# A change to a kernel

A Trainium2 kernel in raw Bass. Each change is traced through the code before it is run; then its result is given, and at the end why.

## The inputs

From the reference program:

~~~python
kernel_name = 'mk_recurrent_d1_jaxref_r4_9cc255'
~~~

The reference program's inputs, by name, type and shape:

~~~text
L0_attn_u: float32 [8, 1024, 256]
L0_attn_D: float32 [256]
L0_attn_Lambda_re: float32 [64]
L0_attn_Lambda_im: float32 [64]
L0_attn_log_dt: float32 [256]
L0_attn_W_re: float32 [256, 64]
L0_attn_W_im: float32 [256, 64]
L0_ffn_w_gate: float32 [704, 256]
L0_ffn_w_up: float32 [704, 256]
L0_ffn_w_down: float32 [256, 704]
~~~

## The kernel

This version passes the check below. Parts that the changes do not touch are left out, as marked.

~~~python
from contextlib import ExitStack
import numpy as np
import concourse.bass as bass
from concourse import mybir
F32 = mybir.dt.float32
F16 = mybir.dt.float16
BF16 = mybir.dt.bfloat16
U32 = mybir.dt.uint32
I32 = mybir.dt.int32
ALU = mybir.AluOpType
ACT = mybir.ActivationFunctionType
AX_X = mybir.AxisListType.X
AX_XY = mybir.AxisListType.XY
P = 128
SEQS, LSEQ, H = 8, 1024, 256
NT = SEQS * LSEQ // P
NP = NT // 2
BPS = LSEQ // P
TAPS = 128
NS = 64
I = 704
BLK = 16
NB = I // BLK
XB = H // BLK
KT = H // P
NC = 2 * (NB + XB)
RT = (I + P - 1) // P
NC11 = 2 * I // P
JO, JI = 8, 2
FH, FA = 4, 8
C2 = 2
NQ = H // C2
G8 = 8
EPS = 1e-5
TINY = 1e-12
SHRINK = 1.0 + 2.0 ** -22
XS = 2.0 ** 11
CS = 2.0 ** 8
MAGIC = 1.5 * 2.0 ** 23
SQ = 0.15625 * 2.0 ** 22
C0 = 1.375 * 2.0 ** 22
EXPONENT = 0x7F800000
EXP1 = 2.0 ** 23
PARTS = ((0, NQ // 2), (NQ // 2, NQ // 4 * 3), (NQ // 4 * 3, NQ))
class Steps:
    def __init__(self, eng, sem):
        self.eng, self.sem, self.n = eng, sem, 0
    def mark(self, ins):
        ins.then_inc(self.sem, 1)
        self.n = self.n + 1
        return ins
    def settle(self, upto=None):
        self.eng.wait_ge(self.sem, self.n if upto is None else upto)
def after(eng, sem, value):
    if not isinstance(value, int) or value > 0:
        eng.wait_ge(sem, value)
def build(nc, u, u_rev, D, Lre, Lim, logdt, Wre, Wim, wg, wu, wd, out):
    kpad = nc.dram_tensor("kpad", (H, 2, 3 * P), F16)
# ... lines 59 to 61 left out
    with ExitStack() as ctx:
        ctx.enter_context(nc.allow_non_contiguous_dma(reason="a small load of D"))
        def sb(name, shape, dt):
            return ctx.enter_context(nc.sbuf_tensor(name, shape, dt))
        def sem(name):
            return ctx.enter_context(nc.semaphore(name))
# ... lines 68 to 72 left out
        id16 = sb("id16", [P, P], F16)
# ... lines 74 to 79 left out
        def carve(words):
            used[0] += words
            assert used[0] <= 14336
            return work[:, used[0] - words:used[0]]
        hilo = [carve(2 * I).bitcast(F16).rearrange("p (t c) -> p t c", t=2) for _ in range(2)]
        sg = carve(I)
        hT = [carve(I).bitcast(F16).rearrange("p (c t) -> p c t", c=NC11) for _ in range(2)]
        tpl_words = [carve(4 * 2 * P) for _ in range(2)]
        tpl = [words.bitcast(F16).rearrange("p (r c) -> p r c", c=2 * P) for words in tpl_words]
        LATE = used[0]
# ... lines 90 to 93 left out
        xhl = [xhl_words[:, 2 * H * i:2 * H * (i + 1)].bitcast(F16).rearrange("p (t c) -> p t c", t=2) for i in range(2)]
        xT_words = carve(4 * H)
        xT = [xT_words[:, 2 * H * i:2 * H * (i + 1)].bitcast(F16).rearrange("p (t c k) -> p t c k", t=2, c=4) for i in range(2)]
# ... lines 97 to 101 left out
        def small(words):
            su[0] += words
            assert su[0] <= 864
            return sm[:, su[0] - words:su[0]]
        HB, XH = slice(0, 2 * NB), slice(2 * NB, NC)
# ... lines 107 to 113 left out
        ps = ctx.enter_context(nc.psum_tensor("ps", [P, 4096], F32))
        p_gu = ps[:, 0:2 * I]
        p_hT = ps[:, 1536:1536 + I].bitcast(F16).rearrange("p (c t) -> p c t", c=NC11)
        p_hT2 = ps[:, 0:I].bitcast(F16).rearrange("p (c t) -> p c t", c=NC11)
        p_dn2 = ps[:, 3072:3072 + H]
        p_dn = ps[:, 2560:3072].rearrange("p (t h) -> p t h", t=2)
        p_cv = ps[:, 3072:3584].rearrange("p (c t) -> p c t", c=G8)
        rs_p, fl_p = (ps[:, 3584 + NC * i:3584 + NC * i + NC] for i in range(2))
        p_xT = ps[:, 1536:2048].bitcast(F16).rearrange("p (t c k) -> p t c k", t=2, c=4)
        yv = xh[:, :, :, :, :].rearrange("p q a t c -> p (q a t c)").bitcast(F32).rearrange(
            "p (q t c) -> p q t c", q=NQ, t=NT)
        def by_two(tiles):
            return tiles.rearrange("p t (q c) -> p t q c", c=C2)
        def x_part(part, g):
            return xh[:, :, part, bass.ds(g * 4, 4), :].rearrange("p q t c -> p t q c")
# ... lines 129 to 150 left out
        k_pad = sem("k_pad")
        k_zero = sem("k_zero")
        k_split = sem("k_split")
        k_dram = sem("k_dram")
        w_blk = sem("w_blk")
        k_max = sem("k_max")
        k_all = sem("k_all")
# ... lines 158 to 171 left out
        w_ca = sem("w_ca")
# ... lines 173 to 183 left out
        x_n = sem("x_n")
        x_r = sem("x_r")
        x_hl = sem("x_hl")
        x_tp = sem("x_tp")
        x_tc = sem("x_tc")
        t_in = [sem(f"t_in{i}") for i in range(2)]
        cv_h = sem("cv_h")
        cv_e = sem("cv_e")
        gu_p = sem("gu_p")
# ... lines 193 to 200 left out
        hl_v = sem("hl_v")
        hT_p = sem("hT_p")
        hT_a = sem("hT_a")
        dn_p = sem("dn_p")
# ... lines 205 to 213 left out
        RW = RT * H
        WW = 2 * RW + 2 * I
        scr, late = [0], [LATE - 1024]
        def scratch(words):
            scr[0] += words
            assert scr[0] <= LATE - 1024
            return work[:, scr[0] - words:scr[0]]
        def lasting(words):
            late[0] += words
            assert late[0] <= LATE
            return work[:, late[0] - words:late[0]]
# ... lines 225 to 259 left out
        W_MATS = ((0, nbk), (nbk, 2 * nbk), (2 * nbk, WW // BLK))
        W_COLS = (slice(0, RW), slice(RW, 2 * RW), slice(2 * RW, WW))
# ... lines 262 to 268 left out
        def by_block(words, b0, b1):
            sc = wrs[:, b0:b1].rearrange("p (b k) -> p b k", k=1).to_broadcast([P, b1 - b0, BLK])
            return words.rearrange("p (b k) -> p b k", k=BLK), sc
        def part_of(cols, out, part, width, scale):
            q = r_f16[:, cols, :].rearrange("p (t b) k -> p t (b k)", b=width // BLK)
            o = out[:, :, part * width:(part + 1) * width]
            sc = scale[:, cols, :].rearrange("p c (o i) -> p c o i", o=1)
            return q, o, sc.to_broadcast([P, cols.stop - cols.start, JO, JI])
        def columns(x, ch):
            return slice(0 if ch else 2 * NB, NC if x else 2 * NB)
        def pieces(x, ch):
            c = columns(x, ch)
            if not ch:
                return [c]
            middle = NC // 2 if x else NB
            return [slice(0, middle), slice(middle, c.stop)]
        def pieces_before(it):
            return 2 * it + 1 if not isinstance(it, int) or it > 0 else it + 2
        C_GATE, C_FLOOR, C_DOWN, C_CONV, C_ROUND = range(5)
# ... lines 288 to 292 left out
        DOWN_BANK = [512 * b for b in (4, 5, 6, 4, 5)]
# ... lines 294 to 299 left out
        NF = NT // 4
        S_CONV = NP // 4
        PAIRS = (H // G8) // 3
        S_TAIL = S_CONV + 2 * PAIRS
        def groups_before(it):
            return min((it - S_CONV) // 2 * 3 + (it - S_CONV) % 2 * 2, H // G8) if it > S_CONV else 0
        def groups_of(it):
            return groups_before(it + 1) - groups_before(it)
        PEEL = 4
        FIRST = NT // 4 - 2
        OPEN = [min(it for it in range(NP) if groups_before(it + 1) >= q1 * C2 // G8) for q0, q1 in PARTS]
        @block.sync
        def _(sp):
            def load_x(p, par):
                after(sp, x_r, p - 1)
                sp.dma_start(xin[1 - par], u_t[:, bass.ds(p * 2, 2), :]).then_inc(x_in[par], 16)
            sp.dma_start(dt, bass.AP(logdt.tensor, logdt.offset, [[0, P], [1, H]])).then_inc(s_small, 16)
            for m, w in enumerate((Lre, Lim)):
                dst = (lre, lim)[m]
                for half in range(2):
                    sp.dma_start(dst[64 * half:64 * half + 64, :], w.rearrange("(n o) -> n o", o=1)).then_inc(s_small, 16)
            for m, w in enumerate((Wre, Wim)):
                for half in range(2):
                    sp.dma_start(wn[:, m, :, 64 * half:64 * half + 64],
                                 w.rearrange("(t p) n -> p t n", p=P)).then_inc(s_wn, 16)
            sp.wait_ge(s_const, 2)
            sp.dma_start(dk[0:P:FA, :], D.rearrange("(o g) -> o g", g=16)).then_inc(s_d, 16)
            for m, w in enumerate((wg, wu)):
                base = wraw[:, m * RW:(m + 1) * RW].rearrange("p (t k) -> p t k", k=H)
                sp.dma_start(base[:, 0:RT - 1, :], w[0:(RT - 1) * P, :].rearrange("(t p) k -> p t k", p=P)).then_inc(s_w, 16)
                sp.dma_start(base[0:I - (RT - 1) * P, RT - 1, :], w[(RT - 1) * P:I, :]).then_inc(s_w, 16)
            sp.dma_start(wraw[:, 2 * RW:].rearrange("p (t i) -> p t i", t=2),
                         wd.rearrange("(t p) i -> p t i", p=P)).then_inc(s_w, 16)
            for i in range(4):
                sp.dma_start(gbuf[:, 16 * i:16 * i + 16, :], urev[:, 16 * i:16 * i + 16, :]).then_inc(s_xa[i], 16)
            for p in range(2):
                load_x(p, p)
            sp.wait_ge(k_zero, 1)
            for lo in (0, 2 * P - 1):
                w = P - 1 if lo == 0 else P
                sp.dma_start(kpad.ap()[:, :, lo:lo + w].rearrange("(p a) b i -> p (a b) i", p=P),
                             zero.bitcast(F16).rearrange("p (r i) -> p r i", i=P)[:, :, 0:w]).then_inc(k_pad, 16)
            load_x(2, 0)
            sp.dma_start(u_last, u_t[:, NT - 2:NT, :]).then_inc(u_in, 16)
            def store_filter():
                sp.wait_ge(k_split, 2)
                for part, src in enumerate((kh, kl)):
                    for a in range(8):
                        sp.dma_start(
                            bass.AP(kpad, part * 3 * P + P - 1 + 16 * a, [[16 * 6 * P, 16], [6 * P, 16], [1, 16]]),
                            src[a:P:FA, :].rearrange("p (g b) -> p g b", b=16)).then_inc(k_dram, 16)
            def load_t(n, par):
                after(sp, cv_h, n - 1)
                sp.dma_start(tpl[par], bass.AP(kpad, n * (4 * 6 * P), [[1, P], [3 * P, 8], [1, 2 * P]])
                             ).then_inc(t_in[par], 16)
            def copy_input(i):
                rows = LSEQ if i < SEQS - 1 else LSEQ - 2 * P
                sp.dma_start(out[i:i + 1, 0:rows], u[i:i + 1, 0:rows]).then_inc(o_in, 16)
            for it in range(PEEL):
                load_x(it + 3, (it + 1) % 2)
                if it == 2:
                    store_filter()
                copy_input(it)
            for it in range(PEEL, S_CONV):
                load_x(it + 3, (it + 1) % 2)
                copy_input(it)
            sp.wait_ge(k_pad, 32)
            sp.wait_ge(k_dram, 16 * 16)
            sp.wait_ge(w_ca, 13)
            load_t(0, 0)
            sp.wait_ge(x_hl, 2 * S_CONV + 4)
            load_t(1, 1)
            with sp.Fori(0, PAIRS - 1) as q:
                for par in range(2):
                    load_x(q * 2 + (S_CONV + par + 3), 1 - par)
                    for k in range(4 - 2 * par):
                        load_t(q * 6 + (4 * par + k + 2), k % 2)
            for it in range(S_TAIL - 2, NP - 3):
                load_x(it + 3, (it + 1) % 2)
                for n in range(2 * groups_before(it) + 2, min(2 * groups_before(it + 1) + 2, H // 4)):
                    load_t(n, n % 2)
            for n in range(2 * groups_before(NP - 3) + 2, H // 4):
                load_t(n, n % 2)
            for n in range(2):
                sp.wait_ge(f_t, n + 1)
                sp.dma_start(out_t[:, NT - 2 + n:NT - 1 + n, :], gbuf[:, NT - 2 + n:NT - 1 + n, :]).then_inc(f_st, 16)
            sp.wait_ge(f_st, 32)
        @block.gpsimd
        def _(pool):
# ... lines 389 to 401 left out
            def tables(it, x, ch):
                cols = columns(x, ch)
                pool.wait_ge(b6_v, it + 1)
                after(pool, hl_v, it - 1)
                pool.wait_ge(x_hl, it * 2 + 4 if x else 2 * NP)
                if ch:
                    after(pool, p2_v, it - 1)
# ... lines 409 to 427 left out
            def a_low(g):
                pool.wait_ge(a_hi, g + 1)
                nc.gpsimd.tensor_tensor(x_part(1, g), by_two(gbuf[:, 4 * g:4 * g + 4, :]), x_part(0, g), ALU.subtract
                                        ).then_inc(a_lp, 1)
            def gated(n, part):
                q0, q1 = PARTS[part]
                pool.wait_ge(g_a, n * 4 + 4)
                pool.wait_ge(cv_e, q1 * C2 // G8)
                gc = by_two(gbuf[:, 4 * n:4 * n + 4, :])[:, :, q0:q1, :]
                yc = yv[:, q0:q1, 4 * n:4 * n + 4, :].rearrange("p q t c -> p t q c")
                nc.gpsimd.tensor_tensor(gc, gc, yc, ALU.mult).then_inc(f_p, 1)
            def add_out(t0, t1):
                nc.gpsimd.dma_start(out_t[:, t0:t1, :], gbuf[:, t0:t1, :], accum_op=ALU.add).then_inc(f_out, 16)
# ... lines 441 to 470 left out
            for it in range(NP):
                tables(it, it < NP - 2, it >= 1)
                if it < NP - 2:
                    pool.wait_ge(x_hl, 2 * (it + 3))
                else:
                    pool.wait_ge(hl_v, it)
                if it < S_CONV:
                    a_low(it * 2)
# ... lines 479 to 488 left out
        def _(act):
            def a_scale(g):
                for t in range(4):
                    tile = gbuf[:, bass.ds(g * 4 + t, 1), :].rearrange("p o h -> p (o h)")
                    ins = nc.scalar.activation(tile, tile, ACT.Identity, scale=rs_c[:, bass.ds(g * 4 + t, 1)],
                                               bias=nm_c[:, bass.ds(g * 4 + t, 1)])
                ins.then_inc(a_xs, 1)
            def a_high(g, count):
                act.wait_ge(a_xs, count)
                if isinstance(g, int) and g == 0:
                    act.wait_ge(k_max, 1)
                    act.wait_ge(w_ca, 13)
                nc.scalar.activation(x_part(0, g), by_two(gbuf[:, bass.ds(g * 4, 4), :]), ACT.Copy).then_inc(a_hi, 1)
            def x_norm(p, par):
                act.wait_ge(x_in[par], (p - par) * 8 + 16)
                for t in range(2):
                    tile = xin[1 - par][:, t, :]
                    ins = nc.scalar.activation(tile, tile, ACT.Identity, scale=rstd[:, bass.ds(p * 2 + t, 1)],
                                               bias=nmr[:, bass.ds(p * 2 + t, 1)])
                ins.then_inc(x_n, 1)
            def x_copy(p, par):
                act.wait_ge(x_tp, p + 1)
                after(act, gu_p, p * 2 - 2)
                nc.scalar.copy(xT[par], p_xT).then_inc(x_tc, 1)
            def h_copy(n, par, src=p_hT):
                act.wait_ge(hT_p, n + 1)
                after(act, dn_p, n - 1)
                nc.scalar.copy(hT[par], src).then_inc(hT_a, 1)
            def silu_gate(m):
                act.wait_ge(gu_p, m + 1)
                after(act, h_v, m)
                nc.scalar.activation(sg, p_gu[:, 0:I], ACT.Silu, scale=con[:, C_GATE:C_GATE + 1]).then_inc(sg_a, 1)
            def silu_out(n, t, par, src=None):
                act.wait_ge(dn_p, n + 1)
                nc.scalar.activation(gbuf[:, bass.ds(n, 1), :].rearrange("p o h -> p (o h)"),
                                     p_dn[:, t, :] if src is None else src, ACT.Silu,
                                     scale=gsc[par][:, t:t + 1]).then_inc(g_a, 1)
            def square(it, pp, x, ch, n):
                if n == 0:
                    after(act, hl_v, it - 1)
                    after(act, x_hl, it * 2 + 4 if x else 2 * NP)
                c = pieces(x, ch)[n]
                act.wait_ge(v_v, pieces_before(it) + (n + 1))
                nc.scalar.activation(d_bf[:, c], by_blk[pp][:, c], ACT.Square,
                                     scale=float(SQ ** 0.5)).then_inc(sq_a, 1)
            def down_scale(p, par):
                act.wait_ge(p2_v, p + 1)
                after(act, g_a, p * 2 - 2)
                nc.scalar.activation(gsc[par], p2, ACT.Copy, scale=con[:, C_DOWN:C_DOWN + 1]).then_inc(gs_a, 1)
            def y_copy(c8):
                act.wait_ge(cv_h, c8 * 2 + 2)
                nc.scalar.activation(yv[:, bass.ds(c8 * 4, 4), :, :].rearrange("p q t c -> p q c t"),
                                     p_cv.rearrange("p (q c) t -> p q c t", c=C2), ACT.Copy,
                                     scale=con[:, C_CONV:C_CONV + 1]).then_inc(cv_e, 1)
            def step(it, par, x, xt, xn, gu, ch, td, a2=False, cv=0, c0=None, td1=True, first=True):
                if td:
                    h_copy(it * 2 - 4, 0)
                if a2 and first:
                    a_scale(it * 2)
                if gu and first:
                    silu_gate(it * 2)
                square(it, 1 - par, x, ch, 0)
                if ch:
                    square(it, 1 - par, x, ch, 1)
                if td and td1:
                    if a2:
                        after(act, a_lp, it)
                    silu_out(it * 2 - 5, 1, 1 - par)
                if xt:
                    x_copy(it + 1, 1 - par)
                if cv:
                    y_copy(c0)
                if xn:
                    x_norm(it + 3, 1 - par)
                if gu:
                    silu_gate(it * 2 + 1)
                if td:
                    h_copy(it * 2 - 3, 1)
                if a2:
                    if not first:
                        a_scale(it * 2)
                    scaled = it + 7 if isinstance(it, int) and it < 2 else it + (NT // 8 + 1)
                    a_high(it * 2, scaled)
                    a_high(it * 2 + 1, scaled)
                if td:
                    if a2:
                        act.wait_ge(a_lp, it)
                    silu_out(it * 2 - 4, 0, par)
                if ch:
                    down_scale(it - 1, 1 - par)
                if cv == 2:
                    y_copy(c0 + 1)
# ... lines 581 to 587 left out
            for i in range(4):
                act.wait_ge(*((k_row, i + 1) if i < 3 else (k_row4, 1)))
                nc.scalar.activation(kk[:, 8 * i:8 * i + 8, :], uu[:, 8 * i:8 * i + 8, :], ACT.Identity,
                                     bias=phi[:, 3:4]).then_inc(k_turn, 1)
# ... lines 592 to 610 left out
            def weights_out(ns):
                for n in ns:
                    act.wait_ge(w_tr, n + 1)
                    src, dst = w_out[n]
                    nc.scalar.copy(dst, src).then_inc(w_ca, 1)
            def high(m):
                act.wait_ge(w_g, m + 1)
                nc.scalar.copy(gu_hi[m], wraw[:, W_COLS[m]]).then_inc(w_h, 1)
            high(0)
            act.wait_ge(k_pad, 32)
            x_norm(1, 1)
            high(1)
            weights_out(range(0, 6))
            square(-2, 1, True, False, 0)
            weights_out(range(6, 8))
            x_copy(0, 0)
            act.wait_ge(w_g, 3)
            for k in range(2):
                nc.scalar.copy(dn_hi[k], dn_src).then_inc(w_h, 1)
            square(-1, 0, True, False, 0)
            weights_out(range(8, 11))
            x_norm(2, 0)
            act.wait_ge(w_lo, 3)
            silu_gate(0)
            weights_out(range(11, 13))
            x_copy(1, 1)
            for it in range(PEEL):
                step(it, it % 2, True, it >= 1, True, True, it >= 1, it >= 2, a2=True, td1=it >= 3, first=it >= 1)
                if it == 1:
                    for n in range(6, 8):
                        a_scale(2 * n + 1)
            with act.Fori(0, (S_CONV - PEEL) // 2) as q:
                for par in range(2):
                    step(q * 2 + (PEEL + par), par, True, True, True, True, True, True, a2=True)
            act.wait_ge(con_ok, 1)
            with act.Fori(0, PAIRS) as q:
                for par in range(2):
                    step(q * 2 + (S_CONV + par), par, True, True, True, True, True, True, cv=2 - par, c0=q * 3 + 2 * par)
            for it in range(S_TAIL, NP - 2):
                step(it, it % 2, True, True, it < NP - 3, True, True, True, cv=groups_of(it), c0=groups_before(it))
            step(NP - 2, 0, False, True, False, True, True, True)
            step(NP - 1, 1, False, False, False, True, True, True)
            step(NP, 0, False, False, False, False, True, True)
            silu_out(NT - 3, 1, 0)
            for t in range(2):
                h_copy(NT - 2 + t, t, (p_hT, p_hT2)[t])
# ... lines 657 to 659 left out
        def _(dve):
            own = Steps(dve, dve_n)
            V = nc.vector
            def scales(it, pp, x, ch):
                cols = columns(x, ch)
                if x:
                    dve.wait_ge(x_n, it + 3)
                if ch:
                    dve.wait_ge(h_v, it * 2)
                own.mark(V.tensor_reduce(bm[:, cols], by_blk[pp][:, cols], AX_X, ALU.max,
                                         apply_absolute_value=True))
                own.settle()
                own.mark(V.scalar_tensor_tensor(s_[:, cols], bm[:, cols], SHRINK / 6.0, fl[:, cols], ALU.mult, ALU.max))
                own.settle()
                own.mark(V.reciprocal(rs[:, cols], s_[:, cols]))
# ... lines 675 to 692 left out
            def inverse(pp, x, ch, rs=rs):
                own.settle()
                for c in pieces(x, ch):
                    v = by_blk[pp][:, c]
                    sc = rs[:, c].rearrange("p (c k) -> p c k", k=1).to_broadcast([P, c.stop - c.start, BLK])
                    V.tensor_tensor(v, v, sc, ALU.mult).then_inc(v_v, 1)
            def h_largest(it):
                own.settle()
                after(dve, gs_a, it - 1)
                own.mark(V.tensor_reduce(mt, s_[:, HB].rearrange("p (t b) -> p t b", t=2), AX_X, ALU.max))
                own.settle()
                V.tensor_scalar(p2.bitcast(U32), mt.bitcast(U32), EXPONENT, None, ALU.bitwise_and).then_inc(p2_v, 1)
            def h_normalise(it):
                dve.wait_ge(p2_v, it)
                own.mark(V.reciprocal(ti, p2))
                own.settle()
                sh = s_[:, HB].rearrange("p (t b) -> p t b", t=2)
                return V.tensor_tensor(sh, sh, ti.rearrange("p (t o) -> p t o", o=1).to_broadcast([P, 2, NB]), ALU.mult)
            def twice(cols):
                return s_[:, cols].rearrange("p (c i) -> p c i", i=1).to_broadcast([P, cols.stop - cols.start, JI])
            def scale_hi(cols):
                own.settle()
                own.mark(V.tensor_scalar(shi[:, cols, :], twice(cols), XS, None, ALU.mult))
                own.settle()
            def scale_lo(cols):
                own.mark(V.scalar_tensor_tensor(slo[:, cols, :], twice(cols), XS, shi[:, cols, :], ALU.mult, ALU.subtract))
            def round_a(it, pp, n, c):
                dve.wait_ge(sq_a, pieces_before(it) + (n + 1))
                v = by_blk[pp][:, c]
                own.mark(V.scalar_tensor_tensor(v, d_bf[:, c], C0, v, ALU.add, ALU.subtract))
            def round_b(pp, c, seen):
                own.settle(seen)
                return V.scalar_tensor_tensor(r_f16[:, c], d_bf[:, c], C0, by_blk[pp][:, c], ALU.add, ALU.subtract)
            def x_parts(p, par):
                dve.wait_ge(x_r, p + 1)
                after(dve, x_tp, p - 1)
                for part, scale in enumerate((shi, slo)):
                    q, o, sc = part_of(XH, xhl[par], part, H, scale)
                    V.tensor_tensor(o, q, sc, ALU.mult).then_inc(x_hl, 1)
            def x_first(p):
                scales(p - 2, 1 - p, True, False)
                inverse(1 - p, True, False)
            def x_second(p):
                scale_hi(XH)
                scale_lo(XH)
                round_a(p - 2, 1 - p, 0, XH)
                round_b(1 - p, XH, own.n).then_inc(x_r, 1)
                own.settle()
            def h_mult(m, t, par):
                dve.wait_ge(sg_a, m + 1)
                V.tensor_tensor(vb[par][:, I * t:I * t + I], sg, p_gu[:, I:2 * I], ALU.mult).then_inc(h_v, 1)
            def h_parts(p, par, only=(0, 1)):
                own.settle()
                after(dve, hT_p, p * 2 - 2)
                t0, t1 = only[0], only[-1] + 1
                for part, scale in enumerate((shi, slo)):
                    q, o, sc = part_of(slice(NB * t0, NB * t1), hilo[par][:, t0:t1], part, I, scale)
                    ins = V.tensor_tensor(o, q, sc, ALU.mult)
                    own.mark(ins) if part == 0 else ins.then_inc(hl_v, 1)
            own.mark(V.memset(fl[:, XH], TINY))
            own.mark(V.memset(fl[:, HB], 0.0))
# ... lines 754 to 787 left out
            for m, (a, b) in enumerate(W_MATS):
                ins = V.tensor_reduce(mxi[:, m:m + 1], wbm[:, a:b], AX_X, ALU.max)
                own.mark(ins) if m < 2 else ins.then_inc(w_max, 1)
            dve.wait_ge(k_wn, 1)
            V.tensor_copy(wt, ps[:, 0:512].rearrange("p (m h) -> p m h", m=2)).then_inc(k_wt, 1)
            def statistics(i):
                dve.wait_ge(s_xa[i], 16)
                for t in range(NT // 4 * i, NT // 4 * (i + 1)):
                    own.mark(V.bn_stats(stt[:, t * 6:t * 6 + 6], gbuf[:, t, :]))
            def largest_of_rows(made, n, done):
                dve.wait_ge(made, 1)
                own.mark(V.tensor_reduce(mrow[0:n, 0:1], p_row[0:n, :], AX_X, ALU.max))
                own.settle()
                V.tensor_copy(row[0:n, :], mrow[0:n, 0:1].to_broadcast([n, P])).then_inc(done, 1)
# ... lines 802 to 815 left out
            def powers(cols):
                own.mark(V.tensor_scalar(mxo[:, cols], p_all[:, cols], 1e-30, None, ALU.max))
                own.settle()
                own.mark(V.tensor_scalar(mp2[:, cols].bitcast(U32), mxo[:, cols].bitcast(U32), EXPONENT, None,
                                         ALU.bitwise_and))
                own.settle()
                own.mark(V.reciprocal(minv[:, cols], mp2[:, cols]))
# ... lines 823 to 849 left out
            own.mark(V.tensor_copy(rstd[:], ps[:, 0:NT]))
            V.tensor_copy(nmr[:], ps[:, NT:2 * NT]).then_inc(ln_ok, 1)
            dve.wait_ge(k_aw, 1)
            a1 = uu[:, 16:24, :]
# ... lines 854 to 861 left out
            def round_matrix(m):
                v, d = wraw[:, W_COLS[m]], w_d16[m]
                dve.wait_ge(w_sq, m + 1)
                own.settle()
                own.mark(V.scalar_tensor_tensor(v, d, C0, v, ALU.add, ALU.subtract))
                own.settle()
                own.mark(V.scalar_tensor_tensor(v, d, C0, v, ALU.add, ALU.subtract))
                own.settle()
                q, sc = by_block(v, W_MATS[m][0], W_MATS[m][1])
                V.tensor_tensor(q, q, sc, ALU.mult).then_inc(w_g, 1)
            def low(m):
                lo, src, hi = ((gu_lo[0], wraw[:, W_COLS[0]], gu_hi[0]), (gu_lo[1], wraw[:, W_COLS[1]], gu_hi[1]),
                               (dn_lo, dn_src, dn_hi[0]))[m]
                dve.wait_ge(w_h, m + 1)
                V.tensor_tensor(lo, src, hi, ALU.subtract).then_inc(w_lo, 1)
# ... lines 877 to 912 left out
            def step(it, par, x, gu, ch, first=True):
                pp = 1 - par
                cols, parted = columns(x, ch), pieces(x, ch)
                scales_and_largest(it, pp, x, ch)
                inverse(pp, x, ch, rs_p)
                if gu and first:
                    h_mult(it * 2, 0, par)
                for n, c in enumerate(parted):
                    round_a(it, pp, n, c)
                last = round_b(pp, cols, own.n)
                dve.wait_ge(tb_p, it + 1)
                if x:
                    last.then_inc(x_r, 1)
                else:
                    own.mark(last)
                if ch:
                    if x:
                        dve.wait_ge(x_r, it + 3)
                    h_parts(it - 1, pp)
                if x:
                    own.settle()
                    x_parts(it + 2, par)
                if gu:
                    h_mult(it * 2 + 1, 1, par)
# ... lines 937 to 944 left out
            def loop(s0, s1):
                start = own.n
                with dve.Fori(0, (s1 - s0) // 2) as q:
                    for par in range(2):
                        own.n = q * (2 * per_step) + (start + par * per_step)
                        step(q * 2 + (s0 + par), par, True, True, True)
                own.n = start + per_step * (s1 - s0)
# ... lines 952 to 964 left out
            def gate_y(t0, t1):
                dve.wait_ge(g_a, t1)
                gc = by_two(gbuf[:, t0:t1, :])
                return V.tensor_tensor(gc, gc, yv[:, :, t0:t1, :].rearrange("p q t c -> p t q c"), ALU.mult)
# ... lines 969 to 977 left out
        def _(pe):
            T = nc.tensor
            pe.wait_ge(s_wn, 16 * 4)
            pe.wait_ge(k_zero, 1)
            for m in range(2):
                for t in range(2):
                    last = T.transpose(ps[:, 256 * m + 128 * t:256 * m + 128 * t + 128], wn[:, m, t, :], id32)
            last.then_inc(k_wn, 1)
            pe.wait_ge(w_max, 1)
            T.transpose(p_row[0:3, :], mxi[:, 0:3], id32).then_inc(w_row, 1)
# ... lines 988 to 990 left out
            pe.wait_ge(k_wt, 1)
            T.matmul(ps[:, 0:2 * NT], flip, rn_r, start=True, stop=True).then_inc(fl_ok, 1)
            pe.wait_ge(k_af, 1)
            pe.wait_ge(ln_ok, 1)
            f4 = fmat.rearrange("p (b j h) g -> p j b h g", b=16, h=FH)
            for g in range(16):
                for j in range(FH):
                    last = T.matmul(p_k[32 * j:32 * j + 32, 64 * g:64 * g + 64],
                                    amat[:, P * g + 32 * j:P * g + 32 * j + 32], f4[:, j, :, :, g], start=True, stop=True)
            last.then_inc(k_mm, 1)
            def transposed_gate_up(n):
                mat, part, k = n // 4, n // 2 % 2, n % 2
                pe.wait_ge((w_h, w_lo)[part], mat + 1)
                src = (st_hi, st_lo)[part].rearrange("p (m t k c) -> p m t k c", m=2, t=RT, k=KT)
                dst = w_out[n][0]
                for t in range(RT):
                    w = min(P, I - t * P)
                    last = T.transpose(dst[:, t * P:t * P + w], src[0:w, mat, t, k, :], id16[0:w, 0:w])
                last.then_inc(w_tr, 1)
            def transposed_down(n):
                pe.wait_ge(*((w_h, 4) if n < 3 else (w_lo, 3)))
                src, c0, chunks = (sd_hi, 4 * n, NC11) if n < 3 else (sd_lo, 4 * (n - 3), RT)
                dst = ps[:, DOWN_BANK[n]:DOWN_BANK[n] + 512].bitcast(F16).rearrange("p (c h) -> p c h", h=H)
                for c in range(c0, min(c0 + 4, chunks)):
                    for t in range(2):
                        last = T.transpose(dst[:, c - c0, t * P:t * P + P], src[:, t, c * P:c * P + P], id16[:])
                last.then_inc(w_tr, 1)
            for n in range(0, 8):
                if n >= 5:
                    pe.wait_ge(w_ca, n - 4)
                transposed_gate_up(n)
            def x_transpose(p, par):
                pe.wait_ge(x_hl, p * 2 + 2)
                after(pe, x_tc, p)
                after(pe, hT_a, p * 2 - 5)
                for t in range(2):
                    for c in range(4):
                        last = T.transpose(p_xT[:, t, c, :], xhl[par][:, t, c * P:c * P + P], id16[:])
                last.then_inc(x_tp, 1)
            def gate_up(m, t, par, first):
                if first is not None:
                    pe.wait_ge(x_tc, first)
                after(pe, h_v, m)
                spans = [(0, 512), (512, 1024), (1024, 2 * I)]
                todo = [(0, 0), (0, 1), (1, 0), (1, 1), (2, 0), (3, 0)]
                for n, (c, part) in enumerate(todo):
                    for a, b in spans:
                        last = T.matmul(p_gu[:, a:b], xT[par][:, t, c, :], wgu[:, part, c % 2, a:b],
                                        start=(n == 0), stop=(n == len(todo) - 1))
                last.then_inc(gu_p, 1)
            def h_transpose(n, t, par, dst=p_hT, copied=None):
                after(pe, hT_a, n if dst is p_hT else n - 1)
                if copied is not None:
                    pe.wait_ge(x_tc, copied)
                for c in range(NC11):
                    last = T.transpose(dst[:, c, :], hilo[par][:, t, c * P:c * P + P], id16[:])
                last.then_inc(hT_p, 1)
            def down(n, t, dst=None):
                dst = p_dn[:, t, :] if dst is None else dst
                pe.wait_ge(hT_a, n + 1)
                if dst is not p_dn2:
                    after(pe, g_a, n)
                for c in range(NC11):
                    T.matmul(dst, hT[t][:, c, :], wdh[:, c, :], start=(c == 0), stop=False)
                for c in range(RT):
                    last = T.matmul(dst, hT[t][:, c, :], wdl[:, c, :], start=False, stop=(c == RT - 1))
                last.then_inc(dn_p, 1)
            def conv(c8, half):
                pe.wait_ge(t_in[half], c8 * 16 + 16)
                if half == 0:
                    after(pe, cv_e, c8)
                for c in range(4):
                    col = xh[:, (c8 * 4 + half * 2) + c // 2, :, :, c % 2]
                    dst = p_cv[:, 4 * half + c, :]
                    dst1 = dst.rearrange("p (s b) -> p s b", b=BPS)[:, :, 1:BPS]
                    for n, (tp, xp) in enumerate(((0, 0), (0, 1), (1, 0))):
                        T.matmul(dst, tpl[half][:, 2 * c + tp, 0:P], col[:, xp, :],
                                 start=(n == 0), stop=False)
                    for n, (tp, xp) in enumerate(((0, 0), (0, 1), (1, 0))):
                        before = col[:, xp, :].rearrange("p (s b) -> p s b", b=BPS)[:, :, 0:BPS - 1]
                        last = T.matmul(dst1, tpl[half][:, 2 * c + tp, P:2 * P], before, start=False, stop=(n == 2))
                last.then_inc(cv_h, 1)
            def step(it, par, x, gu, td, cv=0):
                if td:
                    pe.wait_ge(hl_v, it - 1)
                    h_transpose(it * 2 - 4, 0, par, copied=min(it + 1, NP))
                if gu:
                    gate_up(it * 2, 0, par, it + 1)
                if x:
                    x_transpose(it + 1, 1 - par)
                if cv:
                    pe.wait_ge(a_lp, NT // 4)
                    conv(groups_before(it), 0)
                if td and it > 2:
                    down(it * 2 - 5, 1)
                if cv:
                    conv(groups_before(it), 1)
                if gu:
                    gate_up(it * 2 + 1, 1, par, None)
                if td:
                    h_transpose(it * 2 - 3, 1, par, copied=it + 2 if x else None)
                if cv == 2:
                    conv(groups_before(it) + 1, 0)
                if td:
                    down(it * 2 - 4, 0)
                if cv == 2:
                    conv(groups_before(it) + 1, 1)
            x_transpose(0, 0)
            pe.wait_ge(w_ca, 8)
            gate_up(0, 0, 0, 1)
            pe.wait_ge(w_pad, 1)
# ... lines 1102 to 1107 left out
            pe.wait_ge(k_one, 1)
            T.transpose(p_all[:, 3:4], row[0:1, :], id32[0:1, 0:1]).then_inc(k_all, 1)
            pe.wait_ge(w_ca, 9)
            transposed_down(3)
            pe.wait_ge(w_ca, 10)
            transposed_down(4)
            x_transpose(1, 1)
            gate_up(1, 1, 0, None)
            pe.wait_ge(w_ca, 13)
            for it in range(1, NP - 1):
                step(it, it % 2, True, True, it >= 2, groups_of(it) if it >= S_CONV else 0)
            step(NP - 1, 1, False, True, True)
            step(NP, 0, False, False, True)
            down(NT - 3, 1)
            for t in range(2):
                pe.wait_ge(hl_v, NP + t)
                h_transpose(NT - 2 + t, t, 1, (p_hT, p_hT2)[t])
            for t in range(2):
                down(NT - 2 + t, t, (None, p_dn2)[t])
_INS = ["L0_attn_u", "L0_attn_D", "L0_attn_Lambda_re", "L0_attn_Lambda_im", "L0_attn_log_dt", "L0_attn_W_re",
        "L0_attn_W_im", "L0_ffn_w_gate", "L0_ffn_w_up", "L0_ffn_w_down"]
def kernel(**inputs):
# ... lines 1130 to 1136 left out
    for name in _INS:
        a = arrays[name]
        args.append(nc.dram_tensor(name, a.shape, mybir.dt.from_np(a.dtype), kind="ExternalInput").ap())
    arrays["u_rev"] = rev
    args.insert(1, nc.dram_tensor("u_rev", rev.shape, F32, kind="ExternalInput").ap())
    out = nc.dram_tensor("out", (SEQS, LSEQ, H), F32, kind="ExternalOutput").ap()
# ... lines 1143 to 1146 left out
~~~

## The check

Each version is built for the chip and then run in the instruction-level simulator with its race detector on. The run must end, and the outputs must be finite and agree with the reference within bounds. A version can fail by a data race, a semaphore race, a deadlock, NaN or inf, wrong values, a read of memory that it has not written, or a refusal by the build. The simulator fills memory that was never written with NaN and refuses most reads of bytes that still belong to an earlier tile.

## Change 1, to the kernel above

~~~diff
--- before.py
+++ after.py
@@ -119,7 +119,6 @@
         p_dn = ps[:, 2560:3072].rearrange("p (t h) -> p t h", t=2)
         p_cv = ps[:, 3072:3584].rearrange("p (c t) -> p c t", c=G8)
         rs_p, fl_p = (ps[:, 3584 + NC * i:3584 + NC * i + NC] for i in range(2))
-        p_xT = ps[:, 1536:2048].bitcast(F16).rearrange("p (t c k) -> p t c k", t=2, c=4)
         yv = xh[:, :, :, :, :].rearrange("p q a t c -> p (q a t c)").bitcast(F32).rearrange(
             "p (q t c) -> p q t c", q=NQ, t=NT)
         def by_two(tiles):
@@ -184,8 +183,8 @@
         x_n = sem("x_n")
         x_r = sem("x_r")
         x_hl = sem("x_hl")
-        x_tp = sem("x_tp")
-        x_tc = sem("x_tc")
+        x_td = [sem(f"x_td{i}") for i in range(2)]
+        h_td = [sem(f"h_td{i}") for i in range(2)]
         t_in = [sem(f"t_in{i}") for i in range(2)]
         cv_h = sem("cv_h")
         cv_e = sem("cv_e")
@@ -355,31 +354,43 @@
             def copy_input(i):
                 rows = LSEQ if i < SEQS - 1 else LSEQ - 2 * P
                 sp.dma_start(out[i:i + 1, 0:rows], u[i:i + 1, 0:rows]).then_inc(o_in, 16)
-            for it in range(PEEL):
-                load_x(it + 3, (it + 1) % 2)
+            def x_transpose(p):
+                sp.wait_ge(x_hl, p * 2 + 2)
+                after(sp, gu_p, p * 2 - 2)
+                sp.dma_start_transpose(xT[p % 2].rearrange("p t c k -> p (t c) k"),
+                                       xhl[p % 2].rearrange("p t c -> p (t c)")).then_inc(x_td[p % 2], 16)
+            def h_transpose(n):
+                sp.wait_ge(hl_v, n // 2 + 1)
+                after(sp, dn_p, n - 1)
+                sp.dma_start_transpose(hT[n % 2], hilo[n // 2 % 2][:, n % 2, :]).then_inc(h_td[n % 2], 16)
+            x_transpose(0)
+            sp.wait_ge(k_all, 1)
+            x_transpose(1)
+            for it in range(NP + 1):
+                if 1 <= it < NP - 1:
+                    x_transpose(it + 1)
+                if it >= 2:
+                    h_transpose(it * 2 - 4)
+                if it < NP - 3:
+                    load_x(it + 3, (it + 1) % 2)
                 if it == 2:
                     store_filter()
-                copy_input(it)
-            for it in range(PEEL, S_CONV):
-                load_x(it + 3, (it + 1) % 2)
-                copy_input(it)
-            sp.wait_ge(k_pad, 32)
-            sp.wait_ge(k_dram, 16 * 16)
-            sp.wait_ge(w_ca, 13)
-            load_t(0, 0)
-            sp.wait_ge(x_hl, 2 * S_CONV + 4)
-            load_t(1, 1)
-            with sp.Fori(0, PAIRS - 1) as q:
-                for par in range(2):
-                    load_x(q * 2 + (S_CONV + par + 3), 1 - par)
-                    for k in range(4 - 2 * par):
-                        load_t(q * 6 + (4 * par + k + 2), k % 2)
-            for it in range(S_TAIL - 2, NP - 3):
-                load_x(it + 3, (it + 1) % 2)
-                for n in range(2 * groups_before(it) + 2, min(2 * groups_before(it + 1) + 2, H // 4)):
+                if it < S_CONV:
+                    copy_input(it)
+                if it == S_CONV:
+                    load_t(1, 1)
+                tiles = [n for n in range(2 * groups_before(it) + 2, 2 * groups_before(it + 1) + 2) if n < H // 4]
+                for n in tiles[:1]:
                     load_t(n, n % 2)
-            for n in range(2 * groups_before(NP - 3) + 2, H // 4):
-                load_t(n, n % 2)
+                if it >= 2:
+                    h_transpose(it * 2 - 3)
+                for n in tiles[1:]:
+                    load_t(n, n % 2)
+                if it == S_CONV - 1:
+                    sp.wait_ge(k_pad, 32)
+                    sp.wait_ge(k_dram, 16 * 16)
+                    sp.wait_ge(w_ca, 13)
+                    load_t(0, 0)
             for n in range(2):
                 sp.wait_ge(f_t, n + 1)
                 sp.dma_start(out_t[:, NT - 2 + n:NT - 1 + n, :], gbuf[:, NT - 2 + n:NT - 1 + n, :]).then_inc(f_st, 16)
@@ -506,13 +517,9 @@
                     ins = nc.scalar.activation(tile, tile, ACT.Identity, scale=rstd[:, bass.ds(p * 2 + t, 1)],
                                                bias=nmr[:, bass.ds(p * 2 + t, 1)])
                 ins.then_inc(x_n, 1)
-            def x_copy(p, par):
-                act.wait_ge(x_tp, p + 1)
-                after(act, gu_p, p * 2 - 2)
-                nc.scalar.copy(xT[par], p_xT).then_inc(x_tc, 1)
             def h_copy(n, par, src=p_hT):
-                act.wait_ge(hT_p, n + 1)
-                after(act, dn_p, n - 1)
+                act.wait_ge(hT_p, n - (NT - 3))
+                act.wait_ge(dn_p, n - 1)
                 nc.scalar.copy(hT[par], src).then_inc(hT_a, 1)
             def silu_gate(m):
                 act.wait_ge(gu_p, m + 1)
@@ -540,9 +547,7 @@
                 nc.scalar.activation(yv[:, bass.ds(c8 * 4, 4), :, :].rearrange("p q t c -> p q c t"),
                                      p_cv.rearrange("p (q c) t -> p q c t", c=C2), ACT.Copy,
                                      scale=con[:, C_CONV:C_CONV + 1]).then_inc(cv_e, 1)
-            def step(it, par, x, xt, xn, gu, ch, td, a2=False, cv=0, c0=None, td1=True, first=True):
-                if td:
-                    h_copy(it * 2 - 4, 0)
+            def step(it, par, x, xn, gu, ch, td, a2=False, cv=0, c0=None, td1=True, first=True):
                 if a2 and first:
                     a_scale(it * 2)
                 if gu and first:
@@ -554,16 +559,12 @@
                     if a2:
                         after(act, a_lp, it)
                     silu_out(it * 2 - 5, 1, 1 - par)
-                if xt:
-                    x_copy(it + 1, 1 - par)
                 if cv:
                     y_copy(c0)
                 if xn:
                     x_norm(it + 3, 1 - par)
                 if gu:
                     silu_gate(it * 2 + 1)
-                if td:
-                    h_copy(it * 2 - 3, 1)
                 if a2:
                     if not first:
                         a_scale(it * 2)
@@ -623,7 +624,6 @@
             weights_out(range(0, 6))
             square(-2, 1, True, False, 0)
             weights_out(range(6, 8))
-            x_copy(0, 0)
             act.wait_ge(w_g, 3)
             for k in range(2):
                 nc.scalar.copy(dn_hi[k], dn_src).then_inc(w_h, 1)
@@ -633,24 +633,23 @@
             act.wait_ge(w_lo, 3)
             silu_gate(0)
             weights_out(range(11, 13))
-            x_copy(1, 1)
             for it in range(PEEL):
-                step(it, it % 2, True, it >= 1, True, True, it >= 1, it >= 2, a2=True, td1=it >= 3, first=it >= 1)
+                step(it, it % 2, True, True, True, it >= 1, it >= 2, a2=True, td1=it >= 3, first=it >= 1)
                 if it == 1:
                     for n in range(6, 8):
                         a_scale(2 * n + 1)
             with act.Fori(0, (S_CONV - PEEL) // 2) as q:
                 for par in range(2):
-                    step(q * 2 + (PEEL + par), par, True, True, True, True, True, True, a2=True)
+                    step(q * 2 + (PEEL + par), par, True, True, True, True, True, a2=True)
             act.wait_ge(con_ok, 1)
             with act.Fori(0, PAIRS) as q:
                 for par in range(2):
-                    step(q * 2 + (S_CONV + par), par, True, True, True, True, True, True, cv=2 - par, c0=q * 3 + 2 * par)
+                    step(q * 2 + (S_CONV + par), par, True, True, True, True, True, cv=2 - par, c0=q * 3 + 2 * par)
             for it in range(S_TAIL, NP - 2):
-                step(it, it % 2, True, True, it < NP - 3, True, True, True, cv=groups_of(it), c0=groups_before(it))
-            step(NP - 2, 0, False, True, False, True, True, True)
-            step(NP - 1, 1, False, False, False, True, True, True)
-            step(NP, 0, False, False, False, False, True, True)
+                step(it, it % 2, True, it < NP - 3, True, True, True, cv=groups_of(it), c0=groups_before(it))
+            step(NP - 2, 0, False, False, True, True, True)
+            step(NP - 1, 1, False, False, True, True, True)
+            step(NP, 0, False, False, False, True, True)
             silu_out(NT - 3, 1, 0)
             for t in range(2):
                 h_copy(NT - 2 + t, t, (p_hT, p_hT2)[t])
@@ -725,7 +724,7 @@
                 return V.scalar_tensor_tensor(r_f16[:, c], d_bf[:, c], C0, by_blk[pp][:, c], ALU.add, ALU.subtract)
             def x_parts(p, par):
                 dve.wait_ge(x_r, p + 1)
-                after(dve, x_tp, p - 1)
+                after(dve, x_td[par], (p - par) * 8)
                 for part, scale in enumerate((shi, slo)):
                     q, o, sc = part_of(XH, xhl[par], part, H, scale)
                     V.tensor_tensor(o, q, sc, ALU.mult).then_inc(x_hl, 1)
@@ -743,7 +742,8 @@
                 V.tensor_tensor(vb[par][:, I * t:I * t + I], sg, p_gu[:, I:2 * I], ALU.mult).then_inc(h_v, 1)
             def h_parts(p, par, only=(0, 1)):
                 own.settle()
-                after(dve, hT_p, p * 2 - 2)
+                after(dve, h_td[0], p * 16 - 16)
+                after(dve, h_td[1], p * 16 - 16)
                 t0, t1 = only[0], only[-1] + 1
                 for part, scale in enumerate((shi, slo)):
                     q, o, sc = part_of(slice(NB * t0, NB * t1), hilo[par][:, t0:t1], part, I, scale)
@@ -1019,17 +1019,9 @@
                 if n >= 5:
                     pe.wait_ge(w_ca, n - 4)
                 transposed_gate_up(n)
-            def x_transpose(p, par):
-                pe.wait_ge(x_hl, p * 2 + 2)
-                after(pe, x_tc, p)
-                after(pe, hT_a, p * 2 - 5)
-                for t in range(2):
-                    for c in range(4):
-                        last = T.transpose(p_xT[:, t, c, :], xhl[par][:, t, c * P:c * P + P], id16[:])
-                last.then_inc(x_tp, 1)
             def gate_up(m, t, par, first):
                 if first is not None:
-                    pe.wait_ge(x_tc, first)
+                    pe.wait_ge(x_td[par], (first + 1 - par) * 8)
                 after(pe, h_v, m)
                 spans = [(0, 512), (512, 1024), (1024, 2 * I)]
                 todo = [(0, 0), (0, 1), (1, 0), (1, 1), (2, 0), (3, 0)]
@@ -1038,16 +1030,13 @@
                         last = T.matmul(p_gu[:, a:b], xT[par][:, t, c, :], wgu[:, part, c % 2, a:b],
                                         start=(n == 0), stop=(n == len(todo) - 1))
                 last.then_inc(gu_p, 1)
-            def h_transpose(n, t, par, dst=p_hT, copied=None):
-                after(pe, hT_a, n if dst is p_hT else n - 1)
-                if copied is not None:
-                    pe.wait_ge(x_tc, copied)
+            def h_transpose(n, t, par, dst):
                 for c in range(NC11):
                     last = T.transpose(dst[:, c, :], hilo[par][:, t, c * P:c * P + P], id16[:])
                 last.then_inc(hT_p, 1)
             def down(n, t, dst=None):
                 dst = p_dn[:, t, :] if dst is None else dst
-                pe.wait_ge(hT_a, n + 1)
+                pe.wait_ge(*((h_td[t], (n - t) * 8 + 16) if n < NT - 2 else (hT_a, n - (NT - 3))))
                 if dst is not p_dn2:
                     after(pe, g_a, n)
                 for c in range(NC11):
@@ -1070,14 +1059,9 @@
                         before = col[:, xp, :].rearrange("p (s b) -> p s b", b=BPS)[:, :, 0:BPS - 1]
                         last = T.matmul(dst1, tpl[half][:, 2 * c + tp, P:2 * P], before, start=False, stop=(n == 2))
                 last.then_inc(cv_h, 1)
-            def step(it, par, x, gu, td, cv=0):
-                if td:
-                    pe.wait_ge(hl_v, it - 1)
-                    h_transpose(it * 2 - 4, 0, par, copied=min(it + 1, NP))
+            def step(it, par, gu, td, cv=0):
                 if gu:
                     gate_up(it * 2, 0, par, it + 1)
-                if x:
-                    x_transpose(it + 1, 1 - par)
                 if cv:
                     pe.wait_ge(a_lp, NT // 4)
                     conv(groups_before(it), 0)
@@ -1087,15 +1071,12 @@
                     conv(groups_before(it), 1)
                 if gu:
                     gate_up(it * 2 + 1, 1, par, None)
-                if td:
-                    h_transpose(it * 2 - 3, 1, par, copied=it + 2 if x else None)
                 if cv == 2:
                     conv(groups_before(it) + 1, 0)
                 if td:
                     down(it * 2 - 4, 0)
                 if cv == 2:
                     conv(groups_before(it) + 1, 1)
-            x_transpose(0, 0)
             pe.wait_ge(w_ca, 8)
             gate_up(0, 0, 0, 1)
             pe.wait_ge(w_pad, 1)
@@ -1111,13 +1092,12 @@
             transposed_down(3)
             pe.wait_ge(w_ca, 10)
             transposed_down(4)
-            x_transpose(1, 1)
             gate_up(1, 1, 0, None)
             pe.wait_ge(w_ca, 13)
             for it in range(1, NP - 1):
-                step(it, it % 2, True, True, it >= 2, groups_of(it) if it >= S_CONV else 0)
-            step(NP - 1, 1, False, True, True)
-            step(NP, 0, False, False, True)
+                step(it, it % 2, True, it >= 2, groups_of(it) if it >= S_CONV else 0)
+            step(NP - 1, 1, True, True)
+            step(NP, 0, False, True)
             down(NT - 3, 1)
             for t in range(2):
                 pe.wait_ge(hl_v, NP + t)
~~~

### Trace

1. Hunks in order.
- Names: the view `p_xT` (ps 1536:2048, bank 3) goes.
- Semaphores: `x_tp`, `x_tc` go; `x_td[0..1]`, `h_td[0..1]` come.
- SP: `x_transpose(p)` fills `xT[p % 2]` and `h_transpose(n)` fills `hT[n % 2]`, both by DMA. The loops over `load_x`, `load_t`, `copy_input` and `store_filter` become one unrolled loop, `it` 0..32.
- ACT: `x_copy` goes; `h_copy` stays only for the last two tiles, with new counts; `step` loses `xt`.
- DVE: `x_parts` waits on `x_td[par]`, `h_parts` on both `h_td`.
- PE: `x_transpose` goes; `h_transpose` is used only in the tail; `gate_up` waits on `x_td`, `down` on `h_td` or `hT_a`.

2. Legality of the new DMA. The operands are F16, 128 partitions, SBUF to SBUF, issued from SP. The Trainium skill (DMA transpose constraints) asks for HWDGE, a 2-byte dtype, a partition count that is a multiple of 16, an SBUF destination and 32-byte alignment. `hilo` t=1 starts 1408*2 = 2816 bytes in, which is 88*32. The printed carves are multiples of 704 or 1024 words (2816 or 4096 bytes), also multiples of 32; the base of `work` is left out. The shapes are [128,1024] to [128,8,128] and [128,1408] to [128,11,128]. The block mapping out[p,c,k] = in[k,128c+p] is what the PE transposes produced. The 3-D output form is the builder's matter.

3. Do two transposing streams overlap? The skill warns of silent corruption between streams on different queues. Every transpose here is issued by `sp`; the Pool DMA in `add_out` accumulates and does not transpose, and the ACT lines printed issue none. One stream only.

4. `x_td` counts. Pair p adds 16 to `x_td[p%2]`. `gate_up` waits (first+1-par)*8: it=0 gives 16; it=1 gives 16 on `x_td[1]`; it=2 gives 32 (pairs 0, 2); it=31 gives (32+1-1)*8 = 256, which is 16 odd pairs. These are exact. `x_parts(p)` waits (p-par)*8: p=2 gives 16 and p=3 gives 16, so pair p-2 has been read before `xhl` is rewritten. Inside Fori the value is an expression, so `after` always waits.

5. Can two DMAs in flight share one count? `x_transpose(p)` waits `gu_p` >= 2p-2, so `gate_up(2p-3)` is done, and its pair p-2 had already waited for that semaphore's full count. The same line protects `xT[p%2]` from being overwritten while read. `h_transpose(n)` waits `dn_p` >= n-1, so `down(n-2)` is done, and it waited for (n-2-t)*8+16. Neither semaphore ever has two DMAs in flight.

6. `h_td` counts. `down(0,0)` waits 16, `down(2,0)` 32, `down(61,1)` (61-1)*8+16 = 496 = 31 odd tiles. `h_parts(2)` waits 16 on each (tiles 0, 1 of `hilo[0]`); `h_parts(3)` waits 32; `h_parts(31)` waits 480 on each, tiles 0..59. That is pair 29, the same buffer. The source wait `hl_v` >= n//2+1 matches the old `it - 1` for n = 2it-4.

7. The tail. SP reaches it=32 with tiles 60 and 61. Tiles 62, 63 use PE: `hT_p` now counts 1, 2 and `h_copy` waits n-61 = 1, 2; `down` waits `hT_a` at 1, 2. `h_copy(62)` waits `dn_p` >= 61, so `down(60)` has finished with `hT[0]`. `p_hT` (banks 3, 4) has no earlier copy to protect in this phase. `p_hT2` overlaps `p_gu`, but `hl_v` >= NP+1 comes after the last `h_mult`, which had waited on `sg_a`.

8. `hT` aliases prologue scratch: its words are 3520..4928, below LATE-1024 = 5952. Formerly ACT order put `h_copy(0)` after all `weights_out`. Is the first DMA write to `hT` now loose? It needs `hl_v` >= 1, so DVE step 1. There `round_a` needs `sq_a` >= 4, produced by ACT after `weights_out(range(11, 13))`, itself after `w_tr` 13. `scales` with `ch` is printed as waiting `h_v` >= 2 (the body of `scales_and_largest` is left out), and `h_mult(1)` needs `gate_up(1)`, behind all PE prologue. DVE prologue comes before it on the same queue. The chain closes without `x_tc`.

9. `xT` lies above LATE, outside `scratch` and `lasting`. `xT[0]` is now written as soon as `x_hl` >= 2, earlier than `x_copy(0, 0)`. Whether prologue data shares those words is in lines left out; `sp.wait_ge(k_all, 1)` holds `x_transpose(1)` to the old place. No printed line uses `xT_words` otherwise.

10. SP blocking, start. `load_x(2)` needs `x_r` 1; `x_transpose(0)` needs `x_hl` 2; `k_all` comes on PE after `gate_up(0)`, which needs only `x_td[0]` 16, already issued. Then `x_transpose(1)`, and `load_x(3)` at it=0 for `x_norm(3)` in ACT step 0. `gate_up(1)` does not need it. No cycle is visible.

11. it=2: `x_transpose(3)` needs `x_hl` 8 and `gu_p` 4, both from step 1; `h_transpose(0)` needs `hl_v` 1; `load_x(5)` needs `x_r` 4. Then `store_filter` waits `k_split` 2 ahead of `h_transpose(1)`. Could `k_split` need that transpose? DVE step 2 does not (`h_parts(1)` has no wait, `x_parts(4)` needs `x_transpose(2)`), while step 3 does (`h_parts(2)`). The `k_split` producer is left out; a producer up to step 2 is safe.

12. Middle, it=8: `load_t(1)`, then `load_t(2)` waits `cv_h` 1. `conv(0,0)` needs only `load_t(0)`, issued at it=7 after the three filter waits. Then `h_transpose(13)`, with `dn_p` 12 from `down(11)`, whose tile was sent at it=7. `load_t(3)` waits `cv_h` 2, `load_t(4)` 3, `load_t(5)` 4. PE step 8 needs tiles 11 and 12 and `load_t` 0..3, all obtainable. it=9 gives n=6, 7, matching the old loop. it=28 gives 62, 63; later ranges are empty.

13. Last trips: `x_transpose(31)` at it=30; `load_x(31)` at it=28. `h_transpose(60)` at it=32 needs `hl_v` 31 and `dn_p` 59, `down(58)` in PE step 31. `h_transpose(61)` needs `dn_p` 60, `down(59)` in PE step 32, whose tile went out at it=31. Progress is complete.

14. Removed PE waits. `x_tc` 1 before `gate_up(0)` also implied `w_ca` 8; `pe.wait_ge(w_ca, 8)` remains. The `hT_a` waits of `x_transpose` and `h_transpose` kept the next write to `p_xT` or `p_hT` behind `h_copy`'s read of `p_hT`, and before the tail those writes are gone. ACT loses `hT_p`, but `silu_out` still waits `dn_p` and `silu_gate` waits `gu_p`.

15. Weighing: the counts, reuse and queue order close on printed lines. The riskiest new access is the DMA write of `hT[0]` over former scratch, closed by `sp.wait_ge(hl_v, n // 2 + 1)` through `sq_a`. The residue is the unseen place of `k_split`, aliases of `xT[0]`, and the builder's 3-D transpose form. A pass is forecast.

Verdict before the run: it passes the check (chance of passing: 71 in 100).

### Result

The version passed the check. It also gave the right result on a Trainium2 chip.

## Why change 1 passed

A near version failed with a semaphore race:

~~~text
SemaphoreRace: SP (I-90) increments semaphore 162:x_td from 32 to 48 and is not ordered after PE (I-3145)'s wait for it >= 32, which can be met by SP (I-84) (incremented it to 32) and also by this update: on hardware the wait may pass after either.
~~~

From that version to this one:

~~~diff
--- before.py
+++ after.py
@@ -184,6 +184,6 @@
         x_r = sem("x_r")
         x_hl = sem("x_hl")
-        x_td = sem("x_td")
-        h_td = sem("h_td")
+        x_td = [sem(f"x_td{i}") for i in range(2)]
+        h_td = [sem(f"h_td{i}") for i in range(2)]
         t_in = [sem(f"t_in{i}") for i in range(2)]
         cv_h = sem("cv_h")
@@ -359,9 +359,9 @@
                 after(sp, gu_p, p * 2 - 2)
                 sp.dma_start_transpose(xT[p % 2].rearrange("p t c k -> p (t c) k"),
-                                       xhl[p % 2].rearrange("p t c -> p (t c)")).then_inc(x_td, 16)
+                                       xhl[p % 2].rearrange("p t c -> p (t c)")).then_inc(x_td[p % 2], 16)
             def h_transpose(n):
                 sp.wait_ge(hl_v, n // 2 + 1)
                 after(sp, dn_p, n - 1)
-                sp.dma_start_transpose(hT[n % 2], hilo[n // 2 % 2][:, n % 2, :]).then_inc(h_td, 16)
+                sp.dma_start_transpose(hT[n % 2], hilo[n // 2 % 2][:, n % 2, :]).then_inc(h_td[n % 2], 16)
             x_transpose(0)
             sp.wait_ge(k_all, 1)
@@ -725,5 +725,5 @@
             def x_parts(p, par):
                 dve.wait_ge(x_r, p + 1)
-                after(dve, x_td, p * 16 - 16)
+                after(dve, x_td[par], (p - par) * 8)
                 for part, scale in enumerate((shi, slo)):
                     q, o, sc = part_of(XH, xhl[par], part, H, scale)
@@ -743,5 +743,6 @@
             def h_parts(p, par, only=(0, 1)):
                 own.settle()
-                after(dve, h_td, p * 32 - 32)
+                after(dve, h_td[0], p * 16 - 16)
+                after(dve, h_td[1], p * 16 - 16)
                 t0, t1 = only[0], only[-1] + 1
                 for part, scale in enumerate((shi, slo)):
@@ -1021,5 +1022,5 @@
             def gate_up(m, t, par, first):
                 if first is not None:
-                    pe.wait_ge(x_td, first * 16)
+                    pe.wait_ge(x_td[par], (first + 1 - par) * 8)
                 after(pe, h_v, m)
                 spans = [(0, 512), (512, 1024), (1024, 2 * I)]
@@ -1036,5 +1037,5 @@
             def down(n, t, dst=None):
                 dst = p_dn[:, t, :] if dst is None else dst
-                pe.wait_ge(*((h_td, n * 16 + 16) if n < NT - 2 else (hT_a, n - (NT - 3))))
+                pe.wait_ge(*((h_td[t], (n - t) * 8 + 16) if n < NT - 2 else (hT_a, n - (NT - 3))))
                 if dst is not p_dn2:
                     after(pe, g_a, n)
~~~

The easiest place to break is the count that PE trusts before it reads `xT`. With one semaphore, `gate_up(2)` waits for 32, meaning pairs 0 and 1. `x_transpose(2)` waits only on `x_hl` 6 and `gu_p` 2, which `gate_up(0)` and `gate_up(1)`, both readers of pair 0, satisfy. Nothing there shows that pair 1 has landed, so its transpose and pair 2's can be in flight together, both raising `x_td`. The message names this: SP's 32 to 48 is not ordered after PE's wait for 32.

The rule stands on the skill page on DMA: in-flight DMAs sharing a semaphore can fill each other's count. The message states it for this pair.

The passing version gives pair 2 `x_td[0]` and pair 1 `x_td[1]`. Pair 3, the next on `x_td[1]`, waits `gu_p` 4, so `gate_up(2)` has already met its wait for 16. `h_td` has the same shape: tile n waits `dn_p` n-1, which leaves tile n-1 possibly in flight, but tile n-2 consumed. `h_td[n % 2]` separates them. The near `h_td` race is likely; the message names only `x_td`. Both versions keep one transposing stream, SP's.

The trace in hindsight. The forecast was right. Step 5 decided it: it asks whether two DMAs in flight share a count and closes it with `gu_p` >= 2p-2 and `dn_p` >= n-1. Step 9 has false words: `k_all` "holds `x_transpose(1)` to the old place". The old call stood after `transposed_down(4)` and the waits `w_ca` 9 and 10; `k_all` is raised before `transposed_down(3)`. Steps 2, 7, 8, 9 and 11 lean partly on left-out lines: the base of `work`, the last `h_parts` calls, `scales_and_largest`, aliases of `xT[0]`, the `k_split` producer. The build and simulator pass settles the operand form and the absence of deadlock; the chip run gave the right result too.

To carry over. When transposes move from an in-order engine to DMA with alternating buffers, check whether the next DMA on the same semaphore can be issued before the earlier one's full count has been awaited; reuse guards two transfers back, with no other ordering between the DMAs, need a semaphore per buffer.
